# Decoder layer: attention, context recurrence and expert feed-forward with gated routing

A Trainium2 kernel in raw Bass, and a series of changes to it. Each change is traced through the code, then its result is given.

The kernel takes the batch two rows at a time as eight pairs and runs every expert's two weight matrices over each pair, so a visit `n` serves one or two active pairs with expert `n % E`. Up and down units are laid out as items, and the attention, recurrence and routing steps are placed by the `FIRST_*` lists (pair 0 and the start of pair 1), and at item numbers by `EARLY` (pairs 1 and 2) and `STEADY`. PE does products and transposes in PSUM banks, ACT does copies, exponentials and high weight halves, DVE does low halves, maxima and sums, Pool helps, and SP issues the DMAs. Each engine runs its own instruction stream; explicit semaphores with running counts per pair, unit or piece order them. From pair 2 on the probabilities are turned by DMA transposes instead of by PE.

## The inputs

The reference program's inputs, by name, type and shape:

~~~text
x: float32 [16, 128, 256]
ctx_1024: float32 [16, 128, 256]
L0_attn_wq: float32 [16, 256, 16]
L0_attn_bq: float32 [16, 1, 16]
L0_attn_wk: float32 [16, 256, 16]
L0_attn_bk: float32 [16, 1, 16]
L0_attn_wv: float32 [16, 256, 16]
L0_attn_bv: float32 [16, 1, 16]
L0_attn_wo: float32 [256, 256]
L0_attn_bo: float32 [256]
L0_xattn_w: float32 [256]
L0_xattn_u: float32 [256]
L0_ffn_Wg: float32 [8, 256]
L0_ffn_W1: float32 [8, 256, 1024]
L0_ffn_b1: float32 [8, 1024]
L0_ffn_W2: float32 [8, 1024, 256]
L0_ffn_b2: float32 [8, 256]
~~~

## The kernel

This version passes the check below. Parts that the changes do not touch are left out, as marked.

~~~python
import itertools
from contextlib import ExitStack
import concourse.bass as bass
from concourse import mybir
F32 = mybir.dt.float32
F32R = mybir.dt.float32r
F16 = mybir.dt.float16
BF16 = mybir.dt.bfloat16
ALU = mybir.AluOpType
ACT = mybir.ActivationFunctionType
AX_X = mybir.AxisListType.X
P = 128
EPS = 1e-5
def decoder_layer(nc, x, ctx_in, wq, wk, wv, wo, cols, bv, bo, wg, w1, b1, w2, b2, out):
    B, S, D = x.shape
    E, _, F = w1.shape
    H = 16
    DH = D // H
    C = D // P
    HC = H // C
    HQ = HC // 2
    FC = F // P
    G = FC // 2
    PAIR = 2
    NPAIR = B // PAIR
    TOK = PAIR * S
    BOTH = 2 * TOK
    VW = DH + 1
    TWO = 2 * DH
    QUADS = PAIR * C * 2
    UNITS = PAIR * C
    PW = C * F // G
    assert S == P and C == 2 and DH == 16 and BOTH == 512 and NPAIR * PAIR == B
    assert len(JOIN) == NPAIR
    VISITS = JOIN[-1] + E
    KEPT = range(E, JOIN[-2] + E)
    def active(n):
        return [p for p in range(NPAIR) if JOIN[p] <= n < JOIN[p] + E]
    def ring(n):
        return sorted(active(n), key=lambda p: p % 3)
    def units(n):
        return FC if len(active(n)) == 2 else G
# ... lines 43 to 51 left out
    ITEMS = plan()
    LINE = [item for line in ITEMS for item in line]
    LAST_DOWN = [max(i for i, (kind, m, _) in enumerate(LINE) if kind == "D" and m == n) for n in range(VISITS)]
# ... lines 55 to 58 left out
    def splits(n, k):
        return [(n + d, i, q) for d, i, q in table(n).get(k, []) if n + d < VISITS and n + d not in KEPT]
# ... lines 61 to 66 left out
    FIRST_UNIT = list(itertools.accumulate((units(n) for n in range(VISITS)), initial=0))
    FIRST_ITEM = list(itertools.accumulate((len(line) for line in ITEMS), initial=0))
    PIECES = FIRST_PIECES + [piece for n in range(VISITS) for k in range(len(ITEMS[n])) for piece in splits(n, k)]
    EVACUATED = list(itertools.accumulate((PAIR * len(active(n)) for n in range(VISITS)), initial=0))
# ... lines 71 to 83 left out
    AT = [places(p) for p in range(NPAIR)]
    def steps(item):
        return [(p, s) for p in range(NPAIR) for s, at in AT[p].items() if at == item]
    with ExitStack() as ctx:
        def sb(name, shape, dt=F32):
            return ctx.enter_context(nc.sbuf_tensor(name, shape, dt))
        def sem(name):
            return ctx.enter_context(nc.semaphore(name))
# ... lines 92 to 176 left out
        up_two = ctx.enter_context(nc.psum_tensor("up_ps", [P, 2, BOTH], F32))
        down_two = ctx.enter_context(nc.psum_tensor("down_ps", [P, 2, 512], F32))
        bank_two = [ctx.enter_context(nc.psum_tensor(f"bank{i}", [P, 2, 512], F32)) for i in range(2)]
# ... lines 180 to 186 left out
        w_parts = nc.dram_tensor("w_parts", [E, 2, 2, G, P, PW], F32, kind="Internal").ap()
# ... lines 188 to 193 left out
        def sequence(n, i, q):
            return PIECES.index((n, i, q))
# ... lines 196 to 229 left out
        scores_ps = sem("scores_ps")
        max_ready = sem("max_ready")
        shifted = sem("shifted")
        probs_ready = sem("probs_ready")
        pt_ps = sem("pt_ps")
        pt_hi_ready = sem("pt_hi_ready")
        pt_ready = sem("pt_ready")
        p_hi_ready = sem("p_hi_ready")
        p_lo_ready = sem("p_lo_ready")
        pt_loaded = [sem(f"pt_loaded{i}") for i in range(2)]
        pv_ps = sem("pv_ps")
        pv_summed = sem("pv_summed")
        inv_ready = sem("inv_ready")
        att_ready = sem("att_ready")
        att_t_ps = sem("att_t_ps")
        att_hi_ready = sem("att_hi_ready")
        att_t_ready = sem("att_t_ready")
        wo_ps = sem("wo_ps")
        x_bo_ready = sem("x_bo_ready")
# ... lines 249 to 297 left out
        CONSTS = 7
        def first(p):
            return p == 0
        def direct(p):
            return p < DIRECT
        def second(p):
            return p == 1
        def by_dma(p):
            return p >= 2
        def turns(p):
            return UNITS * (p - 2)
        def head_banks(p):
# ... lines 310 to 318 left out
        def chunk_done(p, c):
            return C * p + (c + 1 if first(p) else C)
# ... lines 321 to 324 left out
        def gate_banks(b):
            return (down_ps[1], down_ps[1]) if first(b) else (bank[1], bank[3]) if second(b) else (bank[0], bank[0])
# ... lines 327 to 344 left out
        def _(sp):
# ... lines 346 to 352 left out
            def load_piece(m):
# ... lines 354 to 356 left out
                if m >= RAW:
                    before, which, part = PIECES[m - RAW]
                    sp.wait_ge((w1_ready, w2_ready)[which], G * turn_of(before) + part + 1)
                if i == 0:
                    src = w1[n % E].rearrange("(c p) f -> p c f", p=P)[:, :, q * F // G:(q + 1) * F // G]
# ... lines 362 to 364 left out
            def keep(n, i, q):
                sp.wait_ge((w1_ready, w2_ready)[i], G * n + q + 1)
                for part, t in enumerate(((w1_hi, w1_lo), (w2_hi, w2_lo))[i]):
                    sp.dma_start(by_piece(w_parts[n, i, part, q], i), piece(t, i, q).bitcast(F32)).then_inc(kept[i][q], 16)
            def load_kept(n, i, q):
                sp.wait_ge(kept[i][q], 16 * 2 * E)
                sp.wait_ge((up_done, down_done)[i], last_reader(n - 1, q) + 1)
                for part, t in enumerate(((w1_hi, w1_lo), (w2_hi, w2_lo))[i]):
                    sp.dma_start(piece(t, i, q).bitcast(F32), by_piece(w_parts[n % E, i, part, q], i)).then_inc(kept_loaded[i][q], 16)
            def turn_probs(p, u):
                if u >= 2:
                    sp.wait_ge(pv_ps, QUADS * p + 2 * (u - 1))
                sp.wait_ge(p_hi_ready, turns(p) + u + 1)
                sp.dma_start_transpose(pt_hi[:, u % 2].rearrange("p i h t -> p (i h) t"),
                                       p_hi[:, u % 2].rearrange("p i h t -> p (i h t)")).then_inc(pt_loaded[u % 2], 16)
                sp.wait_ge(p_lo_ready, turns(p) + u + 1)
                sp.dma_start_transpose(pt_lo[:, u % 2].rearrange("p i h t -> p (i h) t"),
                                       p_lo[:, u % 2].rearrange("p i h t -> p (i h t)")).then_inc(pt_loaded[u % 2], 16)
            def store(p):
                sp.wait_ge(out_ready, p + 1)
                sp.dma_start(out[PAIR * p:PAIR * (p + 1)].rearrange("j s d -> s j d"), acc[:, p % 2]).then_inc(stored, 16)
            sp.dma_start(x_in[:], x[0:PAIR].rearrange("j s d -> s j d")).then_inc(x_loaded, 16)
            for i in PROJECTIONS:
                sp.dma_start(projections[:, i], (wq, wk, wv, wo)[i].rearrange("(c p) d -> p c d", p=P)).then_inc(proj_loaded[i], 16)
            sp.dma_start(bqk[:], cols[:, 0:2, :]).then_inc(cols_loaded, 16)
            sp.dma_start(wu[:], cols[:, 2:4, :]).then_inc(cols_loaded, 16)
            sp.dma_start(bv_all[:], bv.rearrange("(a d) -> a d", a=1).to_broadcast([P, D])).then_inc(bv_loaded, 16)
            for m in range(3):
# ... lines 393 to 404 left out
                load_piece(m)
            load_x(1)
            for m in range(len(FIRST_PIECES)):
                load_piece(m + RAW)
            for first_piece in FIRST_PIECES:
                keep(*first_piece)
            load_ctx(1)
            for n in range(VISITS):
                for k in range(len(ITEMS[n])):
                    for p, s in steps(FIRST_ITEM[n] + k):
                        if s in TURN and by_dma(p):
                            turn_probs(p, TURN.index(s))
                    for visit, i, q in splits(n, k):
                        load_piece(sequence(visit, i, q) + RAW)
                    for visit, i, q in splits(n, k):
                        if visit < E:
                            keep(visit, i, q)
                    for visit, i, q in loads(n, k):
                        load_kept(visit, i, q)
                    for p, s in steps(FIRST_ITEM[n] + k):
                        if s == X_BIAS and second(p):
# ... lines 426 to 436 left out
        def _(pe):
            def product(ps, hi, lo, rhs_hi, rhs_lo, first=True, last=True):
                nc.tensor.matmul(ps, hi, rhs_hi, start=first, stop=False)
                nc.tensor.matmul(ps, hi, rhs_lo, start=False, stop=False)
                return nc.tensor.matmul(ps, lo, rhs_hi, start=False, stop=last)
            def project(ps, which, c):
                for kc in range(C):
                    cols = slice(c * P, (c + 1) * P)
                    mm = product(ps, proj_hi[:, which, kc, cols], proj_lo[:, which, kc, cols],
                                 xt_hi[:, kc, :], xt_lo[:, kc, :], kc == 0, kc == C - 1)
                return mm
            def project_rows(ps, which, j, rows_hi, rows_lo):
                for kc in range(C):
                    rows = slice(j * S, (j + 1) * S)
# ... lines 451 to 455 left out
                    for j in range(PAIR):
                        mm = nc.tensor.transpose(dst[:, c, j * S:(j + 1) * S], src[:, j, c * P:(c + 1) * P], ident[:])
                return mm
            def scores(p, u):
                c, j = divmod(u, PAIR)
                rows = slice(j * S, (j + 1) * S)
                if j == 0:
                    pe.wait_ge(kd_ready, C * p + c + 1)
                    pe.wait_ge(q_ready, chunk_done(p, c))
                if u == 2 and second(p):
                    pe.wait_ge(att_ready, UNITS * p + 2)
                if u == 2 and by_dma(p):
                    pe.wait_ge(shifted, QUADS * (p - DIRECT) + 4)
                if u == 2 and not first(p):
                    if second(p - 1):
                        pe.wait_ge(x2_biased, p)
                if first(p) and u == 1:
                    pe.wait_ge(k_rest_ready, C)
                    pe.wait_ge(q_ready, C)
                    pe.wait_ge(v_step, 1)
                if first(p) and u == 2:
                    pe.wait_ge(probs_ready, 2)
                for last, (q, k) in enumerate(((q_hi, 0), (q_hi, 1), (q_lo, 0))):
                    for r in range(HC // 2):
# ... lines 480 to 482 left out
                        if last == 2 and r % 2:
                            mm.then_inc(scores_ps, 1)
            def turn_probs(p, u):
                if first(p) and u == 0:
                    pe.wait_ge(probs_ready, 4)
                if first(p) and u == 2:
                    pe.wait_ge(pt_ready, 4)
                if first(p) and u == 3:
                    pe.wait_ge(probs_ready, QUADS)
                if not first(p) and u % 2 == 0:
                    if direct(p):
                        pe.wait_ge(probs_ready, QUADS * p + 2 * u + 4)
                    else:
                        pe.wait_ge(shifted, QUADS * (p - DIRECT) + 2 * u + 4)
                if second(p) and u == 1:
                    pe.wait_ge(route_step, 1)
                for i in range(2):
                    g = 2 * u + i
                    pe.wait_ge(probs_ready, QUADS * p + (g + 1))
                    for h in range(HQ):
                        mm = nc.tensor.transpose(by_head(turned(p, u)[i])[:, h, :], probs[:, u % 2, i, h, :], ident[:])
                    mm.then_inc(pt_ps, 1)
            def weigh_values(p, u):
                c, j = divmod(u, PAIR)
                if u == 0:
                    pe.wait_ge(v_step, 5 * (p + 1))
                if first(p) and u >= 2:
                    pe.wait_ge(probs_ready, QUADS)
                if by_dma(p):
                    if u == 0:
                        pe.wait_ge(shifted, QUADS * (p - DIRECT + 1))
                    if u >= 2:
                        pe.wait_ge(att_ready, UNITS * p + (u - 1))
                    pe.wait_ge(pt_loaded[u % 2], 32 * ((turns(p) + u) // 2 + 1))
                for i in range(2):
                    if not by_dma(p):
                        pe.wait_ge(pt_ready, QUADS * p + (2 * u + i + 1))
                    for h in range(HQ):
                        slot = i * HQ + h
                        ps = value_bank(p, u)[:, slot * 3 * VW:(slot + 1) * 3 * VW]
                        head = c * HC + i * HQ + h
                        hi, lo = pt_hi[:, u % 2, i, h, :], pt_lo[:, u % 2, i, h, :]
                        nc.tensor.matmul(ps, hi, v_cat[:, j, head, :], start=True, stop=False, skip_group_check=True)
                        mm = nc.tensor.matmul(ps[:, 0:2 * VW], lo, v_cat[:, j, head, 0:2 * VW], start=False, stop=True,
                                              skip_group_check=True)
                    mm.then_inc(pv_ps, 1)
            def attend(p, s):
                x_ps, k_bank, q_bank, v_bank = head_banks(p)
                if s == X:
                    pe.wait_ge(x_loaded, 16 * (p + 1))
                    if second(p):
                        pe.wait_ge(att_ready, 1)
                    if p > 1:
                        pe.wait_ge(y1_sum, p)
                    turn(by_chunk(x_ps), x_in).then_inc(xt_ps, 1)
                if s == QK:
                    if p > 1:
                        pe.wait_ge(ctx_t_ready, p)
                    if p > 2:
                        pe.wait_ge(route_step, 5 * (p - 1) + 1)
                    pe.wait_ge(xt_ready, p + 1)
                    for i in range(2 * C):
                        which, c = ((1, 0)[i % 2], i // 2) if first(p) else ((1, 0)[i // C], i % C)
                        if first(p) and i < 2:
                            pe.wait_ge(proj_ready, i + 1)
                        project((q_chunk, k_chunk)[which](p, c), which, c).then_inc((q_ps, k_ps)[which], 1)
                if s == V:
                    if first(p):
                        pe.wait_ge(proj_ready, 3)
                    project_rows(by_tile(v_bank)[:, 0, :], 2, 0, xt_hi, xt_lo)
                    project_rows(by_tile(v_bank)[:, 1, :], 2, 1, xt_hi, xt_lo).then_inc(v_ps, 1)
                if s == SCORES[0]:
                    if not first(p):
                        pe.wait_ge(v_step, 5 * p + 1)
                    if p > 1:
                        pe.wait_ge(route_step, 5 * (p - 1) + 1)
                    if p > 2:
                        pe.wait_ge(x2_biased, p)
                for u in range(UNITS):
                    if s == SCORES[u]:
                        scores(p, u)
                    if s == TURN[u] and not by_dma(p):
                        turn_probs(p, u)
                    if s == VALUES[u]:
                        weigh_values(p, u)
                if s == ATT:
                    pe.wait_ge(att_ready, UNITS * (p + 1))
                    turn(by_chunk(bank[2]), att).then_inc(att_t_ps, 1)
                if s == WO:
                    if first(p):
                        pe.wait_ge(proj_ready, 4)
                    pe.wait_ge(att_t_ready, p + 1)
                    project_rows(by_tile(bank[3])[:, 0, :], 3, 0, att_hi, att_lo)
                    project_rows(by_tile(bank[3])[:, 1, :], 3, 1, att_hi, att_lo).then_inc(wo_ps, 1)
                if s == CTX:
                    pe.wait_ge(ctx_loaded, 16 * (p + 1))
                    turn(by_chunk(bank[1]), ctx_sb).then_inc(ctx_t_ps, 1)
                if s == Y1:
                    pe.wait_ge(y1_ready, p + 1)
                    turn(by_chunk(bank[0]), y1).then_inc(y1t_ps, 1)
                if s == BACK:
                    pe.wait_ge(mix_ready, p + 1)
                    for j in range(PAIR):
                        for c in range(C):
                            mm = nc.tensor.transpose(by_tile(bank[0])[:, j, c * P:(c + 1) * P], mix[:, c, j, :], ident[:])
                    mm.then_inc(x2_ps, 1)
            def route(b, part):
                if part == 0:
                    pe.wait_ge(x2_ready, b + 1)
                    for c in range(C):
                        for t in range(PAIR):
                            mm = nc.tensor.transpose(back_bank(b, c)[:, t * S:(t + 1) * S], x2_all[:, b % 2, t, c * P:(c + 1) * P], ident[:])
                        mm.then_inc(x2t_ps, 1)
                if part == 1:
                    if first(b):
                        pe.wait_ge(dve_setup, DVE_SETUP)
                    if b < 2:
                        pe.wait_ge(k_rest_ready, C * (b + 2))
                    pe.wait_ge(x2t_ready, C * (b + 1))
                    for t in range(PAIR):
                        rows = slice(t * S, (t + 1) * S)
                        ps = logits_bank(b)[:, t * 2 * E:(t + 1) * 2 * E]
                        for kc in range(C):
                            nc.tensor.matmul(ps, x2t_hi[:, kc, b % 3, rows], wg_both[:, kc].rearrange("p k e -> p (k e)"),
                                             start=kc == 0, stop=False, skip_group_check=True)
                            mm = nc.tensor.matmul(ps[:, 0:E], x2t_lo[:, kc, b % 3, rows], wg_both[:, kc, 0, :],
                                                  start=False, stop=kc == C - 1, skip_group_check=True)
                    mm.then_inc(logits_ps, 1)
                if part == 4:
                    if second(b):
                        pe.wait_ge(shifted, QUADS * (b + 1 - DIRECT) + 4)
                    pe.wait_ge(gate_all_ready, b + 1)
                    for t in range(PAIR):
                        mm = nc.tensor.transpose(gate_banks(b)[0][0:3 * E, t * S:(t + 1) * S],
                                                 gate_all[:, t].rearrange("p k e -> p (k e)").bitcast(F32), ident[:])
                    mm.then_inc(gate_t_ps, 1)
                if part == 5:
                    pe.wait_ge(gate_t_ready, b + 1)
                    if first(b):
                        pe.wait_ge(dve_setup, DVE_SETUP)
                    for t in range(PAIR):
                        mm = nc.tensor.matmul(by_tile(gate_banks(b)[1])[:, t, :], gate_t[:, t * S:(t + 1) * S], b2_all[:], start=True, stop=True)
                    mm.then_inc(b2_ps, 1)
            def tokens(t, kc, n):
                at = [p % 3 for p in ring(n)]
                if len(at) == 1:
                    return t[:, kc, at[0], :]
                return t[:, kc, at[0]:at[1] + 1:at[1] - at[0], :]
            def weights(n, i, q):
                if n in KEPT:
                    pe.wait_ge(kept_loaded[i][q], 16 * 2 * (n - E + 1))
                else:
                    pe.wait_ge((w1_ready, w2_ready)[i], G * turn_of(n) + q + 1)
            def up(n, u):
                unit = FIRST_UNIT[n] + u
                if u == 0:
                    for p in active(n):
                        if JOIN[p] == n:
                            pe.wait_ge(x2t_ready, C * (p + 1))
                    if n == 0:
                        pe.wait_ge(v_step, 5 + 1)
                weights(n, 0, u * G // units(n))
                if unit >= 2:
                    pe.wait_ge(gelu_done, unit - 1)
                if units(n) == FC:
                    cols = slice(u * P, (u + 1) * P)
                    for kc in range(C):
                        mm = product(up_ps[unit % 2].rearrange("p (a t) -> p a t", a=2), w1h[:, kc, cols], w1l[:, kc, cols],
                                     tokens(x2t_hi, kc, n), tokens(x2t_lo, kc, n), kc == 0, kc == C - 1)
                else:
                    for k in range(2):
                        cols = slice((2 * u + k) * P, (2 * u + k + 1) * P)
                        for kc in range(C):
                            mm = product(up_ps[unit % 2][:, k * TOK:(k + 1) * TOK], w1h[:, kc, cols], w1l[:, kc, cols],
                                         tokens(x2t_hi, kc, n), tokens(x2t_lo, kc, n), kc == 0, kc == C - 1)
                mm.then_inc(up_done, 1)
            def down(n, u):
                unit = FIRST_UNIT[n] + u
                weights(n, 1, u * G // units(n))
                pe.wait_ge(h_ready, unit + 1)
                pairs = len(active(n))
                if n == 1 and u == 0:
                    pe.wait_ge(x2_biased, 1)
                for k in range(2 // pairs):
                    c = u if pairs == 2 else 2 * u + k
                    for a in sorted(range(pairs), key=lambda a: freed(n, a)):
                        if c == 0 and freed(n, a):
                            pe.wait_ge(added, freed(n, a))
                        for j in range(PAIR):
# ... lines 672 to 676 left out
                            mm = nc.tensor.matmul(ps, lo, w2h[:, c, :], start=False, stop=c == FC - 1 and j == PAIR - 1,
                                                  skip_group_check=True)
                mm.then_inc(down_done, 1)
            def idle_ones(times):
                for _ in range(times):
                    nc.tensor.matmul(bank[1][:, 0:S], ones[:], ones[:], start=True, stop=True)
            def idle_products(ps, times):
                for _ in range(times):
                    nc.tensor.matmul(ps, proj_hi[:, 0, 0, 0:P], proj_hi[:, 0].rearrange("p c d -> p (c d)"), start=True, stop=True)
# ... lines 686 to 718 left out
        def _(act):
# ... lines 720 to 725 left out
            def attend(p, s):
                x_ps = head_banks(p)[0]
                if s == X:
                    act.wait_ge(xt_ps, p + 1)
                    nc.scalar.activation(xt_hi[:], by_chunk(x_ps), ACT.Copy).then_inc(xt_hi_ready, 1)
                for c in range(C):
                    if s == K_COPY:
                        copy_k(p, c)
                    if s == Q_COPY or s == K_COPY and first(p):
                        copy_q(p, c)
                    if s == DIAGONAL[c] and second(p):
                        act.wait_ge(k_rest_ready, C * (p + 1))
                        for a in range(2):
                            i = nc.scalar.activation(kd[:, :, c, a, :], k_both[:, :, c, :], ACT.Copy, scale=parity[:, a:a + 1])
                        i.then_inc(kd_ready, 1)
                for u in range(UNITS):
                    if s == EXPS[u] and direct(p):
                        for i in range(2):
                            g = 2 * u + i
                            act.wait_ge(max_ready, QUADS * p + g + (1 if u % 2 or first(p) and u == 0 else 3))
                            if u >= 2:
                                act.wait_ge(pt_ps, QUADS * p + (g - 3))
                            for h in range(HQ):
                                a = nc.scalar.activation(probs[:, u % 2, i, h, :], by_tile_head(score_banks(p, u)[i], half(p, u))[:, h // 2, h % 2],
                                                         ACT.Exp, bias=neg_max[:, g, h:h + 1])
                            a.then_inc(probs_ready, 1)
                    if s == EXPS[u] and not direct(p):
                        for i in range(2):
                            act.wait_ge(shifted, QUADS * (p - DIRECT) + (2 * u + i + 1))
                            nc.scalar.activation(probs[:, u % 2, i], probs[:, u % 2, i], ACT.Exp).then_inc(probs_ready, 1)
                    if s == TURN[u] and by_dma(p):
                        for i in range(2):
                            act.wait_ge(probs_ready, QUADS * p + (2 * u + i + 1))
                        if turns(p) + u > 1:
                            act.wait_ge(pt_loaded[u % 2], 32 * ((turns(p) + u) // 2))
                        nc.scalar.activation(p_hi[:, u % 2], probs[:, u % 2], ACT.Copy).then_inc(p_hi_ready, 1)
                    if s == TURN[u] and not by_dma(p):
                        for i in range(2):
                            g = 2 * u + i
                            act.wait_ge(pt_ps, QUADS * p + (g + 1))
                            if u > 1:
                                act.wait_ge(pv_ps, QUADS * p + (g - 3))
                            nc.scalar.activation(pt_hi[:, u % 2, i], by_head(turned(p, u)[i]), ACT.Copy).then_inc(pt_hi_ready, 1)
                if s == ATT:
                    act.wait_ge(att_t_ps, p + 1)
                    nc.scalar.activation(att_hi[:], by_chunk(bank[2]), ACT.Copy).then_inc(att_hi_ready, 1)
                if s == CTX:
                    act.wait_ge(ctx_t_ps, p + 1)
                    nc.scalar.activation(ctx_t[:], by_cjt(bank[1]), ACT.Copy).then_inc(ctx_t_ready, 1)
                if s == XEXP:
                    act.wait_ge(y1t_ps, p + 1)
                    k = by_cjt(bank[0])
                    nc.scalar.activation(inc_b[:, :, :, 2:S], k[:, :, :, 1:S - 1], ACT.Exp, scale=-1.0).then_inc(exp_minus_ready, 1)
                    nc.scalar.activation(exp_k[:], k, ACT.Exp).then_inc(exp_k_ready, 1)
                    for c in range(C):
                        a = nc.scalar.activation(exp_uk[:, c], k[:, c], ACT.Exp, bias=wu[:, 1, c:c + 1])
                    a.then_inc(exps_ready, 1)
            def route(b, part):
                if part == 0:
                    if second(b):
                        act.wait_ge(x2t_ps, C * (b + 1))
                        nc.scalar.activation(x2t_hi[:, :, b % 3, :], by_chunk(bank[0]), ACT.Copy).then_inc(x2t_hi_ready, C)
                    for c in range(0 if second(b) else C):
                        act.wait_ge(x2t_ps, C * b + (c + 1))
                        nc.scalar.activation(x2t_hi[:, c, b % 3, :], bank[c][:, 0:TOK], ACT.Copy).then_inc(x2t_hi_ready, 1)
                if part == 3:
                    act.wait_ge(route_step, 5 * b + 3)
                    nc.scalar.activation(route_exps[:], logits[:], ACT.Exp).then_inc(route_exp, 1)
                if part == 4:
                    act.wait_ge(gate_t_ps, b + 1)
                    nc.scalar.activation(gate_t[:], gate_banks(b)[0][0:3 * E, 0:TOK], ACT.Copy).then_inc(gate_t_ready, 1)
            def hidden_hi(n, u):
                unit = FIRST_UNIT[n] + u
                act.wait_ge(gelu_done, unit + 1)
                if unit >= HALF:
                    act.wait_ge(down_done, unit - HALF + 1)
                nc.scalar.activation(h_hi[:, unit % HALF, :], h_all[:, unit % HALL, :], ACT.Copy).then_inc(h_hi_ready, 1)
            def hidden(n, u):
                unit, e = FIRST_UNIT[n] + u, n % E
                act.wait_ge(up_done, unit + 1)
                if unit >= HALL:
                    act.wait_ge(h_ready, unit - HALL + 1)
                for k in range(FC // units(n)):
                    col, wide = e * FC + u * FC // units(n) + k, BOTH * units(n) // FC
# ... lines 810 to 852 left out
                        split_hi(0, i, q)
                if s in ROUTE:
                    route(p, ROUTE.index(s))
            for n in range(VISITS):
                for k, (kind, visit, u) in enumerate(ITEMS[n]):
                    for unit in up_before(FIRST_ITEM[n] + k):
                        hidden_hi(*unit)
                    if kind == "U":
                        hidden(visit, u)
                    for part in FIRST_ROUTE.get(FIRST_ITEM[n] + k, []):
                        route(0, part)
                    for p, s in steps(FIRST_ITEM[n] + k):
                        attend(p, s)
                        if s in ROUTE:
                            route(p, ROUTE.index(s))
                    for visit, i, q in splits(n, k):
                        split_hi(visit, i, q)
        @block.vector
        def _(dve):
            def low(dst, src, hi):
                return nc.vector.tensor_tensor(dst, src, hi.bitcast(F32), ALU.subtract)
            def moments_of(src, which, step, base):
                tiles = len(src)
                for j in range(tiles):
                    i = nc.vector.bn_stats(stats[:, j, :], src[j])
                i.then_inc(step, 1)
                dve.wait_ge(step, 2 * base + 1)
# ... lines 880 to 901 left out
            def scan(i, state, inc):
# ... lines 903 to 906 left out
                return o
            def attend(p, s):
                x_ps, _, _, v_bank = head_banks(p)
                if s == X_LOW:
# ... lines 911 to 926 left out
                for u in range(UNITS):
                    c, j = divmod(u, PAIR)
                    if s == SHIFT[u]:
                        for i in range(2):
                            g = 2 * u + i
                            dve.wait_ge(scores_ps, QUADS * p + (g + 1 if first(p) and u < 2 else 4 * (u // 2) + 4))
                            nc.vector.tensor_reduce(neg_max[:, g, :].rearrange("p (b a) -> p b a", b=2),
                                                    by_tile_head(score_banks(p, u)[i], half(p, u)), AX_X, ALU.max, negate=True).then_inc(max_ready, 1)
                        for i in range(0 if direct(p) else 2):
                            g = 2 * u + i
                            dve.wait_ge(max_ready, QUADS * p + (g + 1))
                            if u >= 2 and not by_dma(p):
                                dve.wait_ge(pt_ps, QUADS * p + (g - 3))
                            if u >= 2 and by_dma(p):
                                dve.wait_ge(p_lo_ready, turns(p) + u - 1)
                            nc.vector.tensor_tensor(probs[:, u % 2, i].rearrange("p (b a) t -> p b a t", b=2),
                                                    by_tile_head(score_banks(p, u)[i], half(p, u)),
# ... lines 944 to 1011 left out
            def route(b, part):
                if part == 0:
                    if second(b):
                        dve.wait_ge(x2t_hi_ready, C * (b + 1))
                        low(x2t_lo[:, :, b % 3, :], by_chunk(bank[0]), x2t_hi[:, :, b % 3, :]).then_inc(x2t_ready, C)
                    for c in range(0 if second(b) else C):
                        dve.wait_ge(x2t_hi_ready, C * b + (c + 1))
                        low(x2t_lo[:, c, b % 3, :], bank[c][:, 0:TOK], x2t_hi[:, c, b % 3, :]).then_inc(x2t_ready, 1)
                if part == 2:
                    dve.wait_ge(logits_ps, b + 1)
                    halves = logits_bank(b)[:, 0:PAIR * 2 * E].rearrange("p (t k e) -> p t e k", t=PAIR, k=2)
                    nc.vector.tensor_reduce(logits[:], halves, AX_X, ALU.add).then_inc(route_step, 1)
                    dve.wait_ge(route_step, 5 * b + 1)
                    nc.vector.tensor_reduce(route_max[:], logits[:], AX_X, ALU.max, negate=True).then_inc(route_step, 1)
                    dve.wait_ge(route_step, 5 * b + 2)
                    nc.vector.tensor_tensor(logits[:], logits[:], over_experts(route_max), ALU.add).then_inc(route_step, 1)
                if part == 3:
                    dve.wait_ge(route_exp, b + 1)
                    nc.vector.tensor_reduce(route_sum[:], route_exps[:], AX_X, ALU.add).then_inc(route_step, 1)
                    dve.wait_ge(route_step, 5 * b + 4)
                    nc.vector.reciprocal(route_inv[:], route_sum[:]).then_inc(route_step, 1)
                    dve.wait_ge(route_step, 5 * b + 5)
                    nc.vector.tensor_tensor(gate[:, b % 3], route_exps[:], over_experts(route_inv), ALU.mult).then_inc(gate_ready, 1)
                    dve.wait_ge(gate_ready, 2 * b + 1)
                    if b > 0:
                        dve.wait_ge(gate_t_ps, b)
                    nc.vector.tensor_copy(gate_all[:, :, 0], gate[:, b % 3])
                    nc.vector.tensor_copy(gate_all[:, :, 2], gate[:, b % 3]).then_inc(gate_ready, 1)
                    dve.wait_ge(gate_ready, 2 * b + 2)
                    low(gate_all[:, :, 1], gate[:, b % 3], gate_all[:, :, 0]).then_inc(gate_all_ready, 1)
                if part == 5:
                    dve.wait_ge(b2_ps, b + 1)
                    nc.vector.tensor_tensor(x2_all[:, b % 2], by_tile(gate_banks(b)[1]), x2_all[:, b % 2], ALU.add).then_inc(x2_biased, 1)
# ... lines 1045 to 1129 left out
        def _(pool):
            def root(which, tiles, step, eps_done, rstd_done, base):
# ... lines 1132 to 1135 left out
                nc.gpsimd.tensor_tensor(rstd[:, which, 0:tiles], var_eps[:, which, 0:tiles], power[:, 0:tiles],
                                        ALU.pow).then_inc(rstd_done, 1)
            def attend(p, s):
                if s == X_BIAS:
                    pool.wait_ge(x_loaded, 16 * (p + 1))
                    if not first(p):
                        pool.wait_ge(y1_sum, p)
                    for j in range(PAIR):
                        i = nc.gpsimd.tensor_tensor(x_bo[:, j], x_in[:, j], bo_all[:], ALU.add)
                    i.then_inc(x_bo_ready, 1)
                if s == WO:
                    root(0, PAIR, ln1_step, ln1_eps, ln1_rstd, p)
                if s == V_SPLIT:
                    if second(p):
                        pool.wait_ge(x2t_ready, C)
                    pool.wait_ge(v_step, 5 * p + 1)
                    nc.gpsimd.tensor_copy(v_hi[:, :, :, 0:DH], values_by_head(v_all)).then_inc(v_step, 1)
                    pool.wait_ge(v_step, 5 * p + 2)
                    nc.gpsimd.tensor_tensor(values_by_head(v_all), values_by_head(v_all), v_hi[:, :, :, 0:DH], ALU.subtract).then_inc(v_step, 1)
                    pool.wait_ge(v_step, 5 * p + 3)
                    nc.gpsimd.tensor_copy(v_mid[:, :, :, 0:DH], values_by_head(v_all)).then_inc(v_step, 1)
                    pool.wait_ge(v_step, 5 * p + 4)
                    nc.gpsimd.tensor_tensor(v_lo[:, :, :, 0:DH], values_by_head(v_all), v_mid[:, :, :, 0:DH], ALU.subtract).then_inc(v_step, 1)
                if s == BACK:
                    root(1, PAIR, ln2_step, ln2_eps, ln2_rstd, p)
# ... lines 1161 to 1195 left out
            finish(NPAIR - 1)
(X, X_LOW, X_BIAS, QK, K_COPY, Q_COPY, K_LOW, Q_LOW, DIAG_0, DIAG_1, V, V_ADD, V_SPLIT,
 S_0, S_1, S_2, S_3, M_0, M_1, M_2, M_3, E_0, E_1, E_2, E_3, T_0, T_1, T_2, T_3, W_0, W_1, W_2, W_3,
 ATT, CTX, WO, NORM1, Y1, XEXP, REC_0, REC_1, REC_2, REC_3, BACK, NORM2,
 R_TURN, R_LOGITS, R_MAX, R_GATE, R_GATE_T, R_BIAS, K_LOW_1, Q_LOW_1) = range(53)
DIAGONAL = (DIAG_0, DIAG_1)
SCORES, SHIFT = (S_0, S_1, S_2, S_3), (M_0, M_1, M_2, M_3)
EXPS, TURN, VALUES = (E_0, E_1, E_2, E_3), (T_0, T_1, T_2, T_3), (W_0, W_1, W_2, W_3)
RECUR = (REC_0, REC_1, REC_2, REC_3)
ROUTE = (R_TURN, R_LOGITS, R_MAX, R_GATE, R_GATE_T, R_BIAS)
JOIN = (0, 5, 9, 13, 17, 21, 25, 29)
STEADY = {X: -66, X_LOW: -65, X_BIAS: -65, QK: -63, K_COPY: -63, Q_COPY: -63, K_LOW: -62, DIAG_0: -62, Q_LOW: -61, V: -60,
          V_ADD: -59, V_SPLIT: -58, S_0: -57, M_0: -57, S_1: -57, M_1: -57, DIAG_1: -53, E_0: -52, E_1: -52, T_0: -50, T_1: -48,
          S_2: -43, S_3: -43, M_2: -42, M_3: -41, E_2: -38, E_3: -38, T_2: -36, W_0: -36, W_1: -35, T_3: -34, W_2: -30, W_3: -27,
          ATT: -24, CTX: -23, WO: -21, NORM1: -19, Y1: -18, XEXP: -18, REC_0: -18, REC_1: -16, REC_2: -14, REC_3: -13,
          BACK: -9, NORM2: -7, R_TURN: -5, R_LOGITS: -3, R_MAX: -2, R_GATE: 0, R_GATE_T: 3, R_BIAS: 5}
EARLY = [
    {E_0: 3, E_1: 3, X_BIAS: 6, T_0: 7, T_1: 8, W_0: 10, W_1: 11, S_2: 13, M_2: 13, S_3: 13, M_3: 13, E_2: 15, E_3: 15, T_2: 17, T_3: 18, W_2: 20, W_3: 21,
     ATT: 22, CTX: 22, WO: 23, NORM1: 25, Y1: 26, XEXP: 26, REC_0: 27, REC_1: 28, REC_2: 29, REC_3: 29, BACK: 31, NORM2: 32, R_TURN: 34,
     R_LOGITS: 36, R_MAX: 37, R_GATE: 41, R_GATE_T: 45, R_BIAS: 47},
    {X: 25, X_LOW: 26, X_BIAS: 27, QK: 29, K_COPY: 29, Q_COPY: 29, K_LOW: 30, Q_LOW: 32, DIAG_0: 33, V: 32, V_ADD: 35, V_SPLIT: 36,
     S_0: 38, M_0: 38, S_1: 38, M_1: 38, DIAG_1: 40, E_0: 41, E_1: 41, T_0: 43, T_1: 45, S_2: 49, M_2: 49, S_3: 49, M_3: 50, W_0: 54, E_2: 54, E_3: 54, W_1: 55, T_2: 56,
     T_3: 58, W_2: 62, W_3: 65, ATT: 68, CTX: 69, WO: 71, NORM1: 73, Y1: 76, XEXP: 76, REC_0: 76, REC_1: 77, REC_2: 79,
     REC_3: 80, BACK: 84, NORM2: 85, R_TURN: 87, R_LOGITS: 89, R_MAX: 90, R_GATE: 91, R_GATE_T: 95, R_BIAS: 97}]
LAG = 3
HALL, HALF, RAW = 3, 4, 12
NORM3_AFTER, STORE_AFTER = 3, 5
FIRST_PIECES = [(0, 0, 0), (0, 0, 1), (0, 0, 2), (0, 0, 3), (0, 1, 0), (0, 1, 1), (0, 1, 2)]
FREE_FIRST = {0: [(0, 1, 3)], 1: [(1, 0, 0)], 2: [(1, 0, 1)], 3: [(1, 0, 2)]}
FREE = [[{0: [(0, 0, 3)], 1: [(1, 0, 0)], 2: [(0, 1, 0)], 3: [(0, 1, 1)], 4: [(1, 0, 1)], 5: [(0, 1, 2)], 6: [(1, 0, 2)],
          7: [(0, 1, 3)]},
         {0: [(0, 0, 3)], 2: [(0, 1, 0)], 3: [(0, 1, 1)], 4: [(1, 0, 0)], 5: [(0, 1, 2)], 7: [(0, 1, 3)], 8: [(1, 0, 1)],
          11: [(1, 1, 0)], 12: [(1, 0, 2)], 15: [(1, 1, 1)], 16: [(1, 0, 3)]}],
# ... lines 1229 to 1231 left out
FIRST_PE = ([(0, s) for s in (X, QK, V, S_0, S_1, S_2, S_3, T_0, T_1, W_0, T_2, W_1, T_3, W_2)]
            + [(1, X), (0, W_3), (0, ATT), (0, CTX), (0, WO), (1, QK), (0, Y1), (1, V), (0, BACK), (1, S_0), (1, S_1), (0, R_TURN)])
FIRST_ACT = ([(0, s) for s in (K_COPY, V, E_0, E_1, T_0, E_2, T_1, E_3, T_2, T_3)]
             + [(1, X), (0, ATT), (0, CTX), (1, K_COPY), (0, XEXP), (1, Q_COPY), (1, DIAG_0), (1, DIAG_1), (0, R_TURN)])
FIRST_DVE = ([(0, s) for s in (K_LOW, DIAG_0, Q_LOW, K_LOW_1, Q_LOW_1, DIAG_1, V_ADD, M_0, M_1, M_2, M_3, T_0, T_1, W_0, W_1, T_2, T_3, W_2)]
             + [(0, W_3), (1, X_LOW), (0, ATT), (0, WO), (0, NORM1), (1, K_LOW), (0, REC_0), (0, REC_1), (0, REC_2), (0, REC_3), (1, V_ADD),
                (0, BACK), (1, Q_LOW), (0, NORM2), (0, R_TURN), (1, M_0), (1, M_1)])
FIRST_POOL = [(0, V_SPLIT), (0, X_BIAS), (0, WO), (0, BACK), (1, V_SPLIT)]
FIRST_ROUTE = {0: [1], 1: [2], 3: [3], 8: [4], 10: [5]}
FIRST_SPLIT = {(0, V): [(0, 0), (0, 1), (0, 2)], (0, T_3): [(0, 3), (1, 0), (1, 1), (1, 2)]}
FIRST_SPLIT_LOW = {(0, X_BIAS): [(0, 0), (0, 1), (0, 2), (0, 3), (1, 0), (1, 1), (1, 2)]}
SETUP_AT = ATT
DIRECT = 1
PROJECTIONS = (1, 0, 2, 3)
PROJ_SCALE = (0.25, 1.0, 1.0, 1.0)
MASKS = 6
DVE_SETUP = 4
def kernel(**inputs):
    import numpy as _np
# ... lines 1251 to 1253 left out
    D = a["x"].shape[2]
    E, F = a["ffn_b1"].shape
# ... lines 1256 to 1268 left out
    for name, v in laid.items():
        arrays[f"in_{name}_dram"] = _np.ascontiguousarray(v)
        args.append(nc.dram_tensor(f"in_{name}_dram", v.shape, mybir.dt.from_np(v.dtype), kind="ExternalInput").ap())
    out = nc.dram_tensor("out_dram", a["x"].shape, F32, kind="ExternalOutput").ap()
# ... lines 1273 to 1275 left out
~~~

## The check

Each version is built for the chip and then run in the instruction-level simulator with its race detector on. The run must end, and the outputs must be finite and agree with the reference within bounds. A version can fail by a data race (a PSUM bank conflict among them), a semaphore race, a deadlock, NaN or inf, wrong values, a read of memory that it has not written, or a refusal by the build. The simulator fills memory that was never written with NaN and refuses most reads of bytes that still belong to an earlier tile.

## Change 1, to the kernel above

~~~diff
--- before.py
+++ after.py
@@ -609,8 +609,6 @@
                                                   start=False, stop=kc == C - 1, skip_group_check=True)
                     mm.then_inc(logits_ps, 1)
                 if part == 4:
-                    if second(b):
-                        pe.wait_ge(shifted, QUADS * (b + 1 - DIRECT) + 4)
                     pe.wait_ge(gate_all_ready, b + 1)
                     for t in range(PAIR):
                         mm = nc.tensor.transpose(gate_banks(b)[0][0:3 * E, t * S:(t + 1) * S],
@@ -652,7 +650,15 @@
                 else:
                     for k in range(2):
                         cols = slice((2 * u + k) * P, (2 * u + k + 1) * P)
-                        for kc in range(C):
+                        if unit == 0:
+                            ps = up_ps[0][:, k * TOK:(k + 1) * TOK]
+                            for kc in range(C):
+                                nc.tensor.matmul(ps, w1h[:, kc, cols], tokens(x2t_hi, kc, n), start=kc == 0, stop=False)
+                                nc.tensor.matmul(ps, w1l[:, kc, cols], tokens(x2t_hi, kc, n), start=False, stop=False)
+                            pe.wait_ge(x2t_ready, C)
+                            for kc in range(C):
+                                mm = nc.tensor.matmul(ps, w1h[:, kc, cols], tokens(x2t_lo, kc, n), start=False, stop=kc == C - 1)
+                        for kc in range(0 if unit == 0 else C):
                             mm = product(up_ps[unit % 2][:, k * TOK:(k + 1) * TOK], w1h[:, kc, cols], w1l[:, kc, cols],
                                          tokens(x2t_hi, kc, n), tokens(x2t_lo, kc, n), kc == 0, kc == C - 1)
                 mm.then_inc(up_done, 1)
@@ -859,14 +865,24 @@
                         hidden_hi(*unit)
                     if kind == "U":
                         hidden(visit, u)
+                    for p, s in steps(FIRST_ITEM[n] + k):
+                        if s not in BY_TABLE:
+                            attend(p, s)
+                        if s in ROUTE and s not in BY_TABLE:
+                            route(p, ROUTE.index(s))
                     for part in FIRST_ROUTE.get(FIRST_ITEM[n] + k, []):
-                        route(0, part)
-                    for p, s in steps(FIRST_ITEM[n] + k):
-                        attend(p, s)
-                        if s in ROUTE:
-                            route(p, ROUTE.index(s))
+                        if ROUTE[part] not in BY_TABLE:
+                            route(0, part)
                     for visit, i, q in splits(n, k):
                         split_hi(visit, i, q)
+                    for part in FIRST_ROUTE.get(FIRST_ITEM[n] + k, []):
+                        if ROUTE[part] in BY_TABLE:
+                            route(0, part)
+                    for p, s in steps(FIRST_ITEM[n] + k):
+                        if s in BY_TABLE:
+                            attend(p, s)
+                        if s in ROUTE and s in BY_TABLE:
+                            route(p, ROUTE.index(s))
         @block.vector
         def _(dve):
             def low(dst, src, hi):
@@ -1202,6 +1218,7 @@
 SCORES, SHIFT = (S_0, S_1, S_2, S_3), (M_0, M_1, M_2, M_3)
 EXPS, TURN, VALUES = (E_0, E_1, E_2, E_3), (T_0, T_1, T_2, T_3), (W_0, W_1, W_2, W_3)
 RECUR = (REC_0, REC_1, REC_2, REC_3)
+BY_TABLE = (E_0, E_1, E_2, E_3, XEXP, R_GATE)
 ROUTE = (R_TURN, R_LOGITS, R_MAX, R_GATE, R_GATE_T, R_BIAS)
 JOIN = (0, 5, 9, 13, 17, 21, 25, 29)
 STEADY = {X: -66, X_LOW: -65, X_BIAS: -65, QK: -63, K_COPY: -63, Q_COPY: -63, K_LOW: -62, DIAG_0: -62, Q_LOW: -61, V: -60,
@@ -1238,7 +1255,7 @@
                 (0, BACK), (1, Q_LOW), (0, NORM2), (0, R_TURN), (1, M_0), (1, M_1)])
 FIRST_POOL = [(0, V_SPLIT), (0, X_BIAS), (0, WO), (0, BACK), (1, V_SPLIT)]
 FIRST_ROUTE = {0: [1], 1: [2], 3: [3], 8: [4], 10: [5]}
-FIRST_SPLIT = {(0, V): [(0, 0), (0, 1), (0, 2)], (0, T_3): [(0, 3), (1, 0), (1, 1), (1, 2)]}
+FIRST_SPLIT = {(0, V): [(0, 0), (0, 1), (0, 2)], (0, E_1): [(0, 3), (1, 0)], (0, CTX): [(1, 1), (1, 2)]}
 FIRST_SPLIT_LOW = {(0, X_BIAS): [(0, 0), (0, 1), (0, 2), (0, 3), (1, 0), (1, 1), (1, 2)]}
 SETUP_AT = ATT
 DIRECT = 1
~~~

The change drops the PE's `shifted` wait in `route` part 4, gives `up` unit 0 its own matmul order, runs the ACT's `BY_TABLE` steps last in each item, and moves entries of `FIRST_SPLIT`. Two things are to be checked: whether the vector engine has finished reading pair 2's scores before the gate transposes overwrite `bank[1]`, and whether ACT's new order leaves no circular wait.

`gate_banks(1)` is `(bank[1], bank[3])`. `EARLY`'s first table is pair 1's and its second is pair 2's: `M_0` and `M_1` of pair 2 stand at item 38, `R_GATE` of pair 1 at 41 and `R_GATE_T` at 45. PE keeps `pe.wait_ge(gate_all_ready, b + 1)`, and the second increment ends DVE's part 3 at item 41. The Trainium skill, "PSUM — Partial Sum Buffer", calls VectorE's queue strict FIFO, and part 3 waits in turn on `route_step` and `gate_ready`, raised by instructions behind the shifts. The reads are over when PE writes.

On ACT the consumers of `E_*` lie in later items: `E_0` at 3, 41 or -52 against `T_0` at 7, 43 or -50; `E_2` at 15, 54 or -38 against `T_2` at 17, 56 or -36; `R_GATE` feeds DVE's part 3 in the same item, with `R_GATE_T` after it, 41 to 45, 91 to 95 and 0 to 3. `XEXP` feeds DVE's `REC_*`, in the same item at 76 and -18, where no other ACT step of that pair stands. At item 8 `route(0, 4)` now follows pair 1's `T_1`, which waits on PE's `pt_ps`; PE waits for `gate_t_ready` at item 10. `hidden_hi` and `hidden` stay first. Both new `FIRST_SPLIT` keys occur in `FIRST_ACT`. Pool's low halves hang on `(0, X_BIAS)`, after `(0, V_SPLIT)`, which the values up to `(0, CTX)` need. No printed wait turns back on ACT. In `up`, unit 0 sums the same three products after the same opening waits.

Verdict: it passes the check.

Result: the version passed the check.

## Change 2, on top of change 1

~~~diff
--- before.py
+++ after.py
@@ -639,6 +639,7 @@
                             pe.wait_ge(x2t_ready, C * (p + 1))
                     if n == 0:
                         pe.wait_ge(v_step, 5 + 1)
+                        pe.wait_ge(x2t_hi_ready, C)
                 weights(n, 0, u * G // units(n))
                 if unit >= 2:
                     pe.wait_ge(gelu_done, unit - 1)
@@ -1220,20 +1221,20 @@
 RECUR = (REC_0, REC_1, REC_2, REC_3)
 BY_TABLE = (E_0, E_1, E_2, E_3, XEXP, R_GATE)
 ROUTE = (R_TURN, R_LOGITS, R_MAX, R_GATE, R_GATE_T, R_BIAS)
-JOIN = (0, 5, 9, 13, 17, 21, 25, 29)
+JOIN = (0, 6, 10, 14, 18, 22, 26, 30)
 STEADY = {X: -66, X_LOW: -65, X_BIAS: -65, QK: -63, K_COPY: -63, Q_COPY: -63, K_LOW: -62, DIAG_0: -62, Q_LOW: -61, V: -60,
           V_ADD: -59, V_SPLIT: -58, S_0: -57, M_0: -57, S_1: -57, M_1: -57, DIAG_1: -53, E_0: -52, E_1: -52, T_0: -50, T_1: -48,
           S_2: -43, S_3: -43, M_2: -42, M_3: -41, E_2: -38, E_3: -38, T_2: -36, W_0: -36, W_1: -35, T_3: -34, W_2: -30, W_3: -27,
           ATT: -24, CTX: -23, WO: -21, NORM1: -19, Y1: -18, XEXP: -18, REC_0: -18, REC_1: -16, REC_2: -14, REC_3: -13,
           BACK: -9, NORM2: -7, R_TURN: -5, R_LOGITS: -3, R_MAX: -2, R_GATE: 0, R_GATE_T: 3, R_BIAS: 5}
 EARLY = [
-    {E_0: 3, E_1: 3, X_BIAS: 6, T_0: 7, T_1: 8, W_0: 10, W_1: 11, S_2: 13, M_2: 13, S_3: 13, M_3: 13, E_2: 15, E_3: 15, T_2: 17, T_3: 18, W_2: 20, W_3: 21,
-     ATT: 22, CTX: 22, WO: 23, NORM1: 25, Y1: 26, XEXP: 26, REC_0: 27, REC_1: 28, REC_2: 29, REC_3: 29, BACK: 31, NORM2: 32, R_TURN: 34,
-     R_LOGITS: 36, R_MAX: 37, R_GATE: 41, R_GATE_T: 45, R_BIAS: 47},
-    {X: 25, X_LOW: 26, X_BIAS: 27, QK: 29, K_COPY: 29, Q_COPY: 29, K_LOW: 30, Q_LOW: 32, DIAG_0: 33, V: 32, V_ADD: 35, V_SPLIT: 36,
-     S_0: 38, M_0: 38, S_1: 38, M_1: 38, DIAG_1: 40, E_0: 41, E_1: 41, T_0: 43, T_1: 45, S_2: 49, M_2: 49, S_3: 49, M_3: 50, W_0: 54, E_2: 54, E_3: 54, W_1: 55, T_2: 56,
-     T_3: 58, W_2: 62, W_3: 65, ATT: 68, CTX: 69, WO: 71, NORM1: 73, Y1: 76, XEXP: 76, REC_0: 76, REC_1: 77, REC_2: 79,
-     REC_3: 80, BACK: 84, NORM2: 85, R_TURN: 87, R_LOGITS: 89, R_MAX: 90, R_GATE: 91, R_GATE_T: 95, R_BIAS: 97}]
+    {E_0: 3, E_1: 3, X_BIAS: 7, T_0: 8, T_1: 9, W_0: 12, W_1: 13, S_2: 15, M_2: 15, S_3: 15, M_3: 15, E_2: 18, E_3: 18, T_2: 20, T_3:
+     21, W_2: 24, W_3: 25, ATT: 27, CTX: 27, WO: 28, NORM1: 30, Y1: 32, XEXP: 32, REC_0: 33, REC_1: 34, REC_2: 35, REC_3: 35, BACK: 38,
+     NORM2: 39, R_TURN: 42, R_LOGITS: 44, R_MAX: 45, R_GATE: 49, R_GATE_T: 53, R_BIAS: 55},
+    {X: 33, X_LOW: 34, X_BIAS: 35, QK: 37, K_COPY: 37, Q_COPY: 37, K_LOW: 38, Q_LOW: 40, DIAG_0: 41, V: 40, V_ADD: 43, V_SPLIT: 44,
+     S_0: 46, M_0: 46, S_1: 46, M_1: 46, DIAG_1: 48, E_0: 49, E_1: 49, T_0: 51, T_1: 53, S_2: 56, M_2: 56, S_3: 56, M_3: 57, W_0: 60,
+     E_2: 60, E_3: 60, W_1: 61, T_2: 62, T_3: 64, W_2: 67, W_3: 69, ATT: 71, CTX: 72, WO: 73, NORM1: 75, Y1: 77, XEXP: 77, REC_0: 77,
+     REC_1: 78, REC_2: 79, REC_3: 80, BACK: 84, NORM2: 85, R_TURN: 87, R_LOGITS: 89, R_MAX: 90, R_GATE: 91, R_GATE_T: 95, R_BIAS: 97}]
 LAG = 3
 HALL, HALF, RAW = 3, 4, 12
 NORM3_AFTER, STORE_AFTER = 3, 5
~~~

The change moves every later entry of `JOIN` back by one visit, retimes both `EARLY` tables, and adds an `x2t_hi_ready` wait at visit 0. Two things are to be checked: whether the pair 2 score reads in `bank[1]` are ordered before pair 1's `R_GATE_T` transposes, and whether each pair's `R_TURN` precedes the first `up` of its `JOIN` visit in PE order.

Pair 2's `S_0`, `M_0`, `S_1` and `M_1` now stand at item 46. Pair 1's `R_GATE` is at 49 and its `R_GATE_T`, which writes `bank[1]`, at 53. Before the transposes PE waits `gate_all_ready >= 2`; that increment is the last instruction of DVE's part 3 at item 49. DVE's queue is strict FIFO, so the shifts of item 46 start first, and part 3 then waits through `route_step` and `gate_ready`, one completion after another. `S_2` at 56 waits `x2_biased >= 2`, given by `R_BIAS` at 55. The score reads are ordered.

Visits 0 to 5 hold pair 0 alone, `G` = 4 up units each. With `LAG = 3`, 24 up and 20 down units precede visit 6, 44 items, and pair 1's `R_TURN` is at 42. With `E` = 8, the most that joins four visits apart allow, visits 6 and 7 have eight units, 8 and 9 four: 48 up and 44 down units, 92 items, precede visit 10, against `R_TURN` at 87. Later pairs have -5. The `x2t_hi_ready` wait asks for 2, which ACT's `(0, R_TURN)` in `FIRST_ACT` gives before any item.

Verdict: it passes the check.

Result: the version passed the check.

## Change 3, on top of change 2

~~~diff
--- before.py
+++ after.py
@@ -609,6 +609,8 @@
                                                   start=False, stop=kc == C - 1, skip_group_check=True)
                     mm.then_inc(logits_ps, 1)
                 if part == 4:
+                    if second(b):
+                        pe.wait_ge(shifted, QUADS * (b + 1 - DIRECT) + 4)
                     pe.wait_ge(gate_all_ready, b + 1)
                     for t in range(PAIR):
                         mm = nc.tensor.transpose(gate_banks(b)[0][0:3 * E, t * S:(t + 1) * S],
@@ -635,7 +637,7 @@
                 unit = FIRST_UNIT[n] + u
                 if u == 0:
                     for p in active(n):
-                        if JOIN[p] == n:
+                        if JOIN[p] == n and n > 0:
                             pe.wait_ge(x2t_ready, C * (p + 1))
                     if n == 0:
                         pe.wait_ge(v_step, 5 + 1)
@@ -1221,7 +1223,7 @@
 RECUR = (REC_0, REC_1, REC_2, REC_3)
 BY_TABLE = (E_0, E_1, E_2, E_3, XEXP, R_GATE)
 ROUTE = (R_TURN, R_LOGITS, R_MAX, R_GATE, R_GATE_T, R_BIAS)
-JOIN = (0, 6, 10, 14, 18, 22, 26, 30)
+JOIN = (0, 5, 9, 13, 17, 21, 25, 29)
 STEADY = {X: -66, X_LOW: -65, X_BIAS: -65, QK: -63, K_COPY: -63, Q_COPY: -63, K_LOW: -62, DIAG_0: -62, Q_LOW: -61, V: -60,
           V_ADD: -59, V_SPLIT: -58, S_0: -57, M_0: -57, S_1: -57, M_1: -57, DIAG_1: -53, E_0: -52, E_1: -52, T_0: -50, T_1: -48,
           S_2: -43, S_3: -43, M_2: -42, M_3: -41, E_2: -38, E_3: -38, T_2: -36, W_0: -36, W_1: -35, T_3: -34, W_2: -30, W_3: -27,
~~~

The change restores the `shifted` wait in `route` part 4, limits the opening `x2t_ready` wait of `up` to visits after 0, and returns `JOIN` to its earlier values under the present `EARLY`. Two things are to be checked: whether pair 1's `R_TURN` precedes the `up` that waits for its `x2t_ready`, and whether unit 0 reads `x2t_lo` only after `x2t_ready` reaches `C`.

`EARLY`'s first table, pair 1's, has `BACK` at item 38, `NORM2` at 39 and `R_TURN` at 42. `JOIN[1]` is 5. Visits 0 to 4 hold pair 0 alone, four up and four down units each, so at most 40 items precede visit 5's first up unit. `up(5, 0)` therefore comes before item 42 on PE, and it executes `pe.wait_ge(x2t_ready, C * (p + 1))` with value 4.

Pair 0 gave 2. The other 2 come from DVE's `route(1, 0)`, after ACT's `x2t_hi_ready`, after `x2t_ps` from PE's own `route(1, 0)` at item 42, behind the wait. PE stops. ACT stops in `hidden(5, 0)` at `up_done`, ahead of that item's `split_hi`. Key 0 of `FREE` holds piece `(0, 0, 3)`, so the high half of visit 5's `w1` piece 3 is never made and DVE, which makes its low half, waits there. DVE cannot reach pair 1's `BACK` and `NORM2`, so Pool's `root` in `BACK`, which takes `ln2_step`, gets no count. The circle is closed.

Unit 0's `x2t_lo` matmuls do follow `pe.wait_ge(x2t_ready, C)`; the run ends elsewhere.

Verdict: it deadlocks.

Result: the version deadlocked.

~~~text
DeadlockException: Deadlock detected!
simulate(): machine quiescent with 29 timeline(s) still parked — deadlock:
  core 0 I-12133: parked on SemWait { wait: SyncWait { sync_type: semaphore, id: 197, ant_name: Some("w1_hi_ready"), wait_mode: sem_ge_imm, wait_value: Some(24), wait_reg: None }, receive_overhead_ns: 7 }
  core 0 I-12135: parked on DeviceAcquire { device: Engine { engine: DVE, component: WAIT_STAGE }, role: OTHER, parts: DeviceParts { mask: 65535, mode: 0 } }
  core 0 I-12137: parked on DeviceAcquire { device: Engine { engine: DVE, component: WAIT_STAGE }, role: OTHER, parts: DeviceParts { mask: 65535, mode: 0 } }
  core 0 I-12139: parked on DeviceAcquire { device: Engine { engine: DVE, component: WAIT_STAGE }, role: OTHER, parts: DeviceParts { mask: 65535, mode: 0 } }
[cut]
~~~

## Change 4, to the kernel above

~~~diff
--- before.py
+++ after.py
@@ -411,9 +411,6 @@
             load_ctx(1)
             for n in range(VISITS):
                 for k in range(len(ITEMS[n])):
-                    for p, s in steps(FIRST_ITEM[n] + k):
-                        if s in TURN and by_dma(p):
-                            turn_probs(p, TURN.index(s))
                     for visit, i, q in splits(n, k):
                         load_piece(sequence(visit, i, q) + RAW)
                     for visit, i, q in splits(n, k):
@@ -462,11 +459,8 @@
                 if j == 0:
                     pe.wait_ge(kd_ready, C * p + c + 1)
                     pe.wait_ge(q_ready, chunk_done(p, c))
-                if u == 2 and second(p):
+                if u == 2 and not first(p):
                     pe.wait_ge(att_ready, UNITS * p + 2)
-                if u == 2 and by_dma(p):
-                    pe.wait_ge(shifted, QUADS * (p - DIRECT) + 4)
-                if u == 2 and not first(p):
                     if second(p - 1):
                         pe.wait_ge(x2_biased, p)
                 if first(p) and u == 1:
~~~

The change removes the SP's calls of `turn_probs` and makes `scores` at `u == 2` wait on `att_ready` for every pair but the first. Two things are to be checked: whether `pt_loaded` still receives the counts that `weigh_values` awaits for `by_dma` pairs, and whether `att_ready` can reach `UNITS * p + 2` from work that precedes `SCORES[2]` in PE order.

SP's `turn_probs` holds the two `dma_start_transpose` that add 16 each to `pt_loaded[u % 2]`, and the diff deletes the calls that ran it for `by_dma` pairs. `weigh_values(2, 0)` still awaits `32 * ((turns(p) + u) // 2 + 1)`, that is 32. This is a fault of its own, but the wait belongs to `W_0`, item 54 of pair 2. PE meets another stop first.

`att_ready` counts `UNITS` = 4 per pair, so pairs 0 and 1 leave 8. In pair 2, `scores` at `u == 2` now waits for `UNITS * p + 2` = 10. Counts 9 and 10 follow `weigh_values` for units 0 and 1, and `EARLY` puts `S_2` at 49, `W_0` at 54 and `W_1` at 55. PE waits at 49 for work that it issues itself at 54.

DVE cannot supply the counts either. At `M_2`, also item 49, it waits `scores_ps >= QUADS * p + 4 * (u // 2) + 4` = 24. Pairs 0 and 1 gave 16 and units 0 and 1 of pair 2 gave 4, total 20; the rest come from the `S_2` and `S_3` matmuls behind PE's wait. PE waits for DVE and DVE for PE: deadlock.

Verdict: it deadlocks.

Result: the version deadlocked.

~~~text
DeadlockException: Deadlock detected!
simulate(): machine quiescent with 13 timeline(s) still parked — deadlock:
  Core 0: PE waits for DVE, DVE waits for PE.
  Core 0: PE is stuck at I-2640 (EventSemaphore, just before kernel.py:475): att_ready (Sem143) is 8 and must be >= 10. DVE I-12160 (TensorTensor, kernel.py:957) would add 1, but comes 19 instructions after I-12126, where DVE is stuck; 23 more instructions would add to it.
  Core 0: DVE is stuck at I-12126 (TensorReduce, kernel.py:927): scores_ps (Sem129) is 20 and must be >= 24. PE I-2650 (Matmult, kernel.py:475) would add 1, but comes 10 instructions after I-2640, where PE is stuck; 43 more instructions would add to it.
  Core 0: ACT is stuck at I-9749 (E
~~~

## Change 5, on top of change 1

~~~diff
--- before.py
+++ after.py
@@ -609,6 +609,8 @@
                                                   start=False, stop=kc == C - 1, skip_group_check=True)
                     mm.then_inc(logits_ps, 1)
                 if part == 4:
+                    if second(b):
+                        pe.wait_ge(shifted, QUADS * (b + 1 - DIRECT) + 4)
                     pe.wait_ge(gate_all_ready, b + 1)
                     for t in range(PAIR):
                         mm = nc.tensor.transpose(gate_banks(b)[0][0:3 * E, t * S:(t + 1) * S],
@@ -635,10 +637,11 @@
                 unit = FIRST_UNIT[n] + u
                 if u == 0:
                     for p in active(n):
-                        if JOIN[p] == n:
+                        if JOIN[p] == n and n > 0:
                             pe.wait_ge(x2t_ready, C * (p + 1))
                     if n == 0:
                         pe.wait_ge(v_step, 5 + 1)
+                        pe.wait_ge(x2t_hi_ready, C)
                 weights(n, 0, u * G // units(n))
                 if unit >= 2:
                     pe.wait_ge(gelu_done, unit - 1)
~~~

The change restores the `shifted` wait in `route` part 4 and, at visit 0, replaces the opening `x2t_ready` wait of `up` with one on `x2t_hi_ready`. Two things are to be checked: whether every visit 0 read of `x2t_lo` follows a wait for `x2t_ready` to reach `C`, and whether earlier readers of `up_ps[0]` have finished before unit 0's first matmul.

Visit 0's first reader of `x2t_lo` is unit 0. It issues its `x2t_hi` matmuls, then `pe.wait_ge(x2t_ready, C)`, then the `x2t_lo` matmuls, for `k` = 0 and again for 1. Units 1 to 3 follow in PE's stream, behind that wait. `route(0, 1)`, which also reads `x2t_lo`, has `pe.wait_ge(x2t_ready, C * (b + 1))`, also 2. The `x2t_hi` reads follow `x2t_hi_ready >= 2`, both counts from ACT's `(0, R_TURN)`.

For `up_ps[0]`, `(0, R_TURN)` ends `FIRST_ACT`, and ACT's queue is strict FIFO, so `x2t_hi_ready` at 2 comes after ACT's earlier reads. On DVE, `FIRST_DVE` has `(1, V_ADD)`, `(0, BACK)`, `(1, Q_LOW)` and `(0, NORM2)` ahead of `(0, R_TURN)`. PE has waited `v_step >= 6` and, in `scores(1, 0)`, `q_ready >= 4`, and in `route(0, 0)` `x2_ready >= 1`. The replaced wait added only the two `low` instructions of `(0, R_TURN)`, whose PSUM operand is `bank[c][:, 0:TOK]`.

The restored wait wants `shifted` at 12: 8 from pair 1 and 4 from pair 2's item 38, before `R_GATE_T` at 45.

Verdict: it passes the check.

Result: the version passed the check.

## Change 6, on top of change 5

~~~diff
--- before.py
+++ after.py
@@ -411,9 +411,6 @@
             load_ctx(1)
             for n in range(VISITS):
                 for k in range(len(ITEMS[n])):
-                    for p, s in steps(FIRST_ITEM[n] + k):
-                        if s in TURN and by_dma(p):
-                            turn_probs(p, TURN.index(s))
                     for visit, i, q in splits(n, k):
                         load_piece(sequence(visit, i, q) + RAW)
                     for visit, i, q in splits(n, k):
@@ -462,11 +459,8 @@
                 if j == 0:
                     pe.wait_ge(kd_ready, C * p + c + 1)
                     pe.wait_ge(q_ready, chunk_done(p, c))
-                if u == 2 and second(p):
+                if u == 2 and not first(p):
                     pe.wait_ge(att_ready, UNITS * p + 2)
-                if u == 2 and by_dma(p):
-                    pe.wait_ge(shifted, QUADS * (p - DIRECT) + 4)
-                if u == 2 and not first(p):
                     if second(p - 1):
                         pe.wait_ge(x2_biased, p)
                 if first(p) and u == 1:
~~~

The change takes the `turn_probs` calls out of the SP's item loop and replaces the `by_dma` pairs' `shifted` wait in `scores` with one on `att_ready`. Two things are to be checked: whether `VALUES[0]` and `VALUES[1]` precede `SCORES[2]` in PE order for those pairs, and whether some instruction still fills `pt_hi` and `pt_lo` and increments `pt_loaded` for them.

`EARLY`'s second table, pair 2's, lists `S_2: 49`, `M_2: 49`, `W_0: 54` and `W_1: 55`; `STEADY` has -43 for `S_2` and -36 and -35 for `W_0` and `W_1`. Both values steps therefore come after `SCORES[2]` on PE. `scores(2, 2)` now waits `att_ready` for `UNITS * p + 2` = 10. Pairs 0 and 1 account for 8, four each, and the next two follow `weigh_values(2, 0)` and `weigh_values(2, 1)`, which PE has not issued.

PE holds at item 49. DVE's `M_2` of that item waits `scores_ps` for 16 + 4 + 4 = 24, while the count stands at 16 from two pairs plus 4 from `S_0` and `S_1`. The missing four come from the score matmuls behind PE's wait. DVE's own pair 2 `W_0` step, which would raise `att_ready`, lies after `M_2`. PE needs DVE, DVE needs PE, and neither moves.

The deleted loop also issued the transposes that fill `pt_hi` and `pt_lo` and raise `pt_loaded` by 32 per unit. `weigh_values` still asks 32 for unit 0, a second fault, but at item 54, which PE never reaches.

Verdict: it deadlocks.

Result: the version deadlocked.

~~~text
DeadlockException: Deadlock detected!
simulate(): machine quiescent with 13 timeline(s) still parked — deadlock:
  Core 0: DVE waits for PE, PE waits for DVE.
  Core 0: DVE is stuck at I-12128 (TensorReduce, kernel.py:946): scores_ps (Sem129) is 20 and must be >= 24. PE I-2652 (Matmult, kernel.py:475) would add 1, but comes 10 instructions after I-2642, where PE is stuck; 43 more instructions would add to it.
  Core 0: PE is stuck at I-2642 (EventSemaphore, just before kernel.py:475): att_ready (Sem143) is 8 and must be >= 10. DVE I-12162 (TensorTensor, kernel.py:976) would add 1, but comes 19 instructions after I-12128, where DVE is stuck; 23 more instructions would add to it.
  Core 0: SP is stuck at I-355 (DMA
~~~

## Change 7, on top of change 2

~~~diff
--- before.py
+++ after.py
@@ -609,6 +609,8 @@
                                                   start=False, stop=kc == C - 1, skip_group_check=True)
                     mm.then_inc(logits_ps, 1)
                 if part == 4:
+                    if second(b):
+                        pe.wait_ge(shifted, QUADS * (b + 1 - DIRECT) + 4)
                     pe.wait_ge(gate_all_ready, b + 1)
                     for t in range(PAIR):
                         mm = nc.tensor.transpose(gate_banks(b)[0][0:3 * E, t * S:(t + 1) * S],
@@ -635,7 +637,7 @@
                 unit = FIRST_UNIT[n] + u
                 if u == 0:
                     for p in active(n):
-                        if JOIN[p] == n:
+                        if JOIN[p] == n and n > 0:
                             pe.wait_ge(x2t_ready, C * (p + 1))
                     if n == 0:
                         pe.wait_ge(v_step, 5 + 1)
~~~

The change restores the `shifted` wait in `route` part 4 and keeps the opening `x2t_ready` wait of `up` only for visits after 0. Two things are to be checked: whether `shifted` can reach its count from work that precedes pair 1's `R_GATE_T` in PE order, and whether unit 0's writes of `up_ps[0]` and reads of `x2t_lo` are ordered by the remaining waits.

For `b` = 1 the restored wait asks `shifted` for `QUADS * (b + 1 - DIRECT) + 4` = 12. Pair 1 supplies 8, two per unit, and pair 2's units 0 and 1 supply 4. `EARLY` puts pair 2's `S_0`, `S_1`, `M_0` and `M_1` at item 46 and pair 1's `R_GATE_T` at 53. `S_0` needs `route_step >= 6`, which `R_MAX` gives at 45 after `R_LOGITS` at 44. `M_0` and `M_1` need `scores_ps >= 20`, whose last four counts come from PE's item 46. Every supplier precedes item 53, so the wait is met.

Unit 0 of visit 0 now opens with `v_step >= 6` and `x2t_hi_ready >= 2`. The latter ends `FIRST_ACT`, whose strict FIFO queue has passed ACT's earlier PSUM reads. DVE's `(1, V_ADD)` is covered by `v_step`, `(1, Q_LOW)` by `q_ready >= 4` in `scores(1, 0)`, and the steps up to `(0, NORM2)` by `x2_ready` in `route(0, 0)`. What the dropped wait alone covered is the pair of `low` instructions in `(0, R_TURN)`, which read `bank[c][:, 0:TOK]`. The `x2t_lo` matmuls come after `pe.wait_ge(x2t_ready, C)`, for each `k`.

Verdict: it passes the check.

Result: the version passed the check.
